# A change to a kernel

A Trainium2 kernel in Tile. Each change is traced through the code before it is run; then its result is given, and at the end why.

## The inputs

From the reference program:

~~~python
kernel_name = 'mk_adj_preln_d4_adj_64_105c52'
~~~

The reference program's inputs, by name, type and shape:

~~~text
x: float32 [3327, 64]
adj: float32 [3327, 3327]
L0_gnn_att_W: float32 [128, 1]
L0_gnn_att_b: float32 [1]
L1_gnn_weight: float32 [64, 64]
L1_gnn_bias: float32 [64]
L2_gnn_W_gat: float32 [64, 64]
L2_gnn_a_gat: float32 [128, 1]
L2_gnn_w_ih_e: float32 [192, 128]
L2_gnn_w_hh_e: float32 [192, 64]
L2_gnn_b_ih_e: float32 [192]
L2_gnn_b_hh_e: float32 [192]
L2_gnn_w_ih_n: float32 [192, 64]
L2_gnn_w_hh_n: float32 [192, 64]
L2_gnn_b_ih_n: float32 [192]
L2_gnn_b_hh_n: float32 [192]
L3_gnn_r: float32 [1]
L3_gnn_w_att: float32 [128, 1]
L3_gnn_b_att: float32 [1]
~~~

## The kernel

This version passes the check below. Parts that the changes do not touch are left out, as marked.

~~~python
import math
from contextlib import ExitStack
import concourse.bass as bass
import concourse.tile as tile
from concourse import mybir
from concourse.masks import make_identity
from concourse._compat import with_exitstack
F32 = mybir.dt.float32
BF = mybir.dt.bfloat16
F8 = mybir.dt.float8e4
AF = mybir.ActivationFunctionType
OP = mybir.AluOpType
AX = mybir.AxisListType
PSUM = bass.MemoryType.PSUM
N = 3327
P = 128
T = 26
NP = T * P
D = 64
BK = 416
LN2 = math.log(2.0)
MIN_NORM = 1e-15
CLIP = 1.0 - 1e-7
# ... lines 24 to 29 stand in the diff
    nc = tc.nc
    V, G, A, PE = nc.vector, nc.gpsimd, nc.scalar, nc.tensor
    const = ctx.enter_context(tc.tile_pool(name="const", bufs=1))
    ident = const.tile([P, P], F32, name="ident")
    make_identity(nc, ident)
    offdiag = const.tile([P, P], F32, name="offdiag")
    V.tensor_scalar(offdiag, ident, -1.0, 1.0, op0=OP.mult, op1=OP.add)
    ones_bf = const.tile([P, P], BF, name="ones_bf")
    V.memset(ones_bf, 1.0)
    def column(value, name):
        t = const.tile([P, 1], F32, name=name)
        V.memset(t, value)
        return t
    one_c = column(1.0, "one_c")
    tiny_c = column(1e-19, "tiny_c")
    nodes = const.tile([P, T], F32, name="nodes")
    V.memset(nodes, 1.0)
    G.affine_select(out=nodes, in_=nodes, pattern=[[-P, T]], compare_op=OP.is_gt, fill=0.0,
# ... lines 48 to 56 stand in the diff
    with nc.allow_non_contiguous_dma(reason="the diagonal"):
        nc.scalar.dma_start(dcol, bass.AP(tensor=adjT.tensor, offset=adjT.offset,
                                          ap=[[NP + 1, P], [P * (NP + 1), T], [1, 1]]))
    def wide(t, n=D):
        return t[:, :, None].to_broadcast([P, T, n])
    def bcast_rows(dram, n=1):
        return bass.AP(tensor=dram.tensor, offset=dram.offset, ap=[[0, P], [1, n]])
    def sqrt_(pool, src, name):
        s0 = pool.tile(list(src.shape), F32, name=name)
        rc = pool.tile(list(src.shape), F32, name=name + "_r")
        A.activation(s0, src, AF.Sqrt)
        V.reciprocal(rc, s0)
        V.tensor_mul(rc, rc, src)
        V.tensor_add(s0, s0, rc)
        V.tensor_scalar(s0, s0, 0.5, None, op0=OP.mult)
        return s0
    def norm_relu(pool, h, dst=None):
        s = pool.tile([P, T], F32, name="ln_s")
        V.reduce_sum(s, X, axis=AX.X)
        V.tensor_scalar(s, s, 1.0 / D, None, op0=OP.mult)
        V.tensor_sub(h, X, wide(s))
# ... lines 78 to 80 left out
        V.reduce_sum(v, sq, axis=AX.X)
        V.tensor_scalar(v, v, 1.0 / D, LN_EPS, op0=OP.mult, op1=OP.add)
        sd = sqrt_(pool, v, "ln_sd")
        V.reciprocal(sd, sd)
        V.tensor_mul(h, h, wide(sd))
        if dst is not None:
            h = h.rearrange("p (o k) d -> p o k d", o=2)
        V.tensor_scalar(h if dst is None else dst, h, 0.0, None, op0=OP.max)
    def to_columns(psum, dst, src, rows, post=None):
        for t0 in range(0, T, 4):
            n = min(4, T - t0)
            pt = psum.tile([P, 4 * P], F32, name="pt")
            for k in range(n):
                PE.transpose(pt[:rows, k * P:(k + 1) * P], src[:, t0 + k, :], ident)
            A.activation(dst[:, t0 * P:(t0 + n) * P], pt[:rows, :n * P], AF.Copy)
    def to_rows(psum, src, rows, use):
        per = 512 // rows
        for t0 in range(0, T, per):
            n = min(per, T - t0)
            pt = psum.tile([P, 512], F32, name="pt")
            for k in range(n):
                PE.transpose(pt[:, k * rows:(k + 1) * rows], src[:, (t0 + k) * P:(t0 + k + 1) * P],
                             ident[:rows, :rows])
            use(t0, n, pt[:, :n * rows].rearrange("p (t d) -> p t d", d=rows))
    def split3(pool, src, name):
# ... lines 106 to 108 left out
        for k in range(3):
# ... lines 110 to 113 left out
            parts.append(part)
        return parts
    def drop_diagonal(a, b, c0, w):
        lo, hi = max(b * P, c0), min((b + 1) * P, c0 + w)
        if lo < hi:
            s = a[:, lo - c0:hi - c0]
            G.tensor_tensor(s, s, offdiag[:, lo - b * P:hi - b * P], op=OP.mult,
                            **({"saturate": False} if a.dtype == F8 else {}))
    def move(tp, hs, x2, m, s, q, r, min_norm2, um, maxn2, isqc):
        def dot(a, b_, name):
            prod = tp.tile([P, T, D], F32, name="prod", bufs=2)
            V.tensor_mul(prod, a, b_)
            o = tp.tile([P, T], F32, name=name)
            V.reduce_sum(o, prod, axis=AX.X)
            return o
        def axpby(a, xx, b_, yy, name):
            o = tp.tile([P, T, D], F32, name=name)
            o2 = tp.tile([P, T, D], F32, name="prod", bufs=2)
            V.tensor_mul(o, xx, wide(a))
            V.tensor_mul(o2, yy, wide(b_))
            V.tensor_add(o, o, o2)
            return o
        ca = dot(hs, m, "ca")
        V.scalar_tensor_tensor(ca, ca, 2.0, s, op0=OP.mult, op1=OP.subtract)
        if q is not None:
            V.tensor_sub(ca, ca, q)
        bx = tp.tile([P, T], F32, name="bx")
        V.tensor_scalar(bx, x2, -1.0, 1.0, op0=OP.mult, op1=OP.add)
        vv = axpby(ca, hs, bx, m, "vv")
        f = tp.tile([P, T], F32, name="f")
        V.tensor_scalar(f, bx, MIN_NORM, None, op0=OP.max)
        th = tp.tile([P, T], F32, name="th")
        if r is None:
            V.tensor_mul(vv, vv, wide(f))
            p2 = dot(vv, vv, "p2")
            by = tp.tile([P, T], F32, name="by")
            V.tensor_scalar(by, p2, -1.0, 1.0, op0=OP.mult, op1=OP.add)
            g = tp.tile([P, T], F32, name="g")
            V.tensor_scalar(g, by, MIN_NORM, None, op0=OP.max)
            V.reciprocal(g, g)
            t = tp.tile([P, T], F32, name="t")
            V.tensor_scalar(t, x2, min_norm2, None, op0=OP.max)
            t = sqrt_(tp, t, "ts")
            V.tensor_mul(t, t, g)
            V.tensor_scalar(t, t, 1e-4, None, op0=OP.max)
            A.activation(th, t, AF.Tanh)
            V.reciprocal(t, t)
            V.tensor_mul(th, th, t)
            V.tensor_mul(th, th, g)
            second = tp.tile([P, T, D], F32, name="second")
            V.tensor_mul(second, hs, wide(th))
            point, p2, bp = vv, p2, by
        else:
            t = dot(vv, vv, "t")
            V.tensor_scalar(t, t, 1e-8, None, op0=OP.max)
            t = sqrt_(tp, t, "ts")
            V.reciprocal(f, f)
            V.scalar_tensor_tensor(t, f, um, t, op0=OP.mult, op1=OP.max)
            A.activation(th, t, AF.Tanh)
            V.reciprocal(t, t)
            V.tensor_mul(th, th, t)
            V.tensor_mul(vv, vv, wide(th))
            point, second, p2, bp = hs, vv, x2, bx
        y2 = dot(second, second, "y2")
        xy = dot(point, second, "xy")
        V.tensor_scalar(xy, xy, 2.0, 1.0, op0=OP.mult, op1=OP.add)
        a1 = tp.tile([P, T], F32, name="a1")
        V.tensor_add(a1, xy, y2)
        res = axpby(a1, point, bp, second, "res")
        V.tensor_mul(y2, y2, p2)
        V.tensor_add(y2, y2, xy)
        V.tensor_scalar(y2, y2, MIN_NORM, None, op0=OP.max)
        V.reciprocal(y2, y2)
        V.tensor_mul(res, res, wide(y2))
        n2 = dot(res, res, "n2")
        V.tensor_scalar(n2, n2, maxn2, None, op0=OP.max)
        n2 = sqrt_(tp, n2, "ns")
        V.reciprocal(n2, n2)
        V.tensor_scalar(n2, n2, 1.0 - 0.004, 1.0, op0=OP.mult, op1=OP.min)
        if isqc is not None:
            V.tensor_scalar(n2, n2, isqc, None, op0=OP.mult)
        V.tensor_mul(res, res, wide(n2))
        V.tensor_add(X, X, res)
    def hyperbolic_series(att, b_att, r, min_norm, min_norm2, ok, masks=None):
        W = 512
# ... lines 199 to 206 stand in the diff
            XT = pers.tile([P, NP], F32, name="XT")
            ET = pers.tile([D, NP], BF, name="ET")
            FT = pers.tile([D, NP], BF, name="FT")
# ... lines 210 to 218 stand in the diff
                bcol = tp.tile([P, 1], F32, name="bcol")
                nc.scalar.dma_start(bcol, bcast_rows(b_att))
                E = tp.tile([P, T, D], F32, name="E")
# ... lines 222 to 228 stand in the diff
                                base=-9, channel_multiplier=1)
                V.tensor_copy(pick, pick32)
                def both(t, k, n):
                    return t.rearrange("p t (g c) -> p t g c", g=2)[:, :, :, k:k + n]
                def twice(t):
                    return t[:, :, None, :].to_broadcast([P, T, 2, t.shape[-1]])
                def parts3(x_, name):
                    o = tp.tile([P, T, 3], F32, name=name)
                    lo = tp.tile([P, T], F32, name=name + "_r")
                    pb = tp.tile([P, T], BF, name=name + "_b")
                    for k in range(3):
                        V.tensor_copy(pb, x_ if k == 0 else lo)
                        V.tensor_copy(o[:, :, k], pb)
                        if k < 2:
                            V.tensor_sub(lo, x_ if k == 0 else lo, o[:, :, k])
                    return o
                H = tp.tile([P, T, D], F32, name="H")
                norm_relu(tp, H)
# ... lines 247 to 269 stand in the diff
                V.scalar_tensor_tensor(good, x2, X2_MIN, nodes, op0=OP.is_ge, op1=OP.mult)
                V.reduce_sum(ok, good, axis=AX.X)
                V.tensor_scalar(ia, x2, 1.0, None, op0=OP.subtract)
# ... lines 273 to 289 stand in the diff
                    V.tensor_copy(both(E, k, src.shape[-1]), twice(src))
                G.memset(both(E, 6, 3), 1.0)
                for k, src in ((0, p0), (3, hm0), (5, h0)):
# ... lines 293 to 315 stand in the diff
                    V.tensor_mul(sq, H, wlr[:, k, None, :].to_broadcast([P, T, D]))
                    V.reduce_sum(o, sq, axis=AX.X)
                    V.tensor_mul(o, o, z)
                V.tensor_scalar(right, right, bcol, None, op0=OP.add)
                pl = parts3(left, "pl")
                V.tensor_copy(F[:, :, 9:12], pl)
# ... lines 322 to 332 stand in the diff
                    V.tensor_copy(leftB[:, :n], Ll[:, 0, :n])
                    for b2 in range(T // 2):
                        if masks is None:
                            adj = wk.tile([P, 2, W], F32, name="adj", bufs=4)[:, :, :n]
                            nc.sync.dma_start(adj, adjT[2 * b2 * P:(2 * b2 + 2) * P, cs]
                                              .rearrange("(s p) i -> p s i", p=P))
                            for s in range(2):
                                drop_diagonal(adj[:, s, :], 2 * b2 + s, c0, n)
                        else:
                            adj = masks[b2][:, :, cs]
                        sig = wk.tile([P, 2, W], F32, name="sig")[:, :, :n]
                        for s in range(2):
                            A.activation(sig[:, s, :], leftB[:, :n], AF.Sigmoid,
# ... lines 346 to 359 stand in the diff
                        w = wk.tile([P, 2, W], F32, name="w")[:, :, :n]
# ... lines 361 to 393 stand in the diff
            pers = st.enter_context(tc.tile_pool(name="hy", bufs=1))
            rows = pers.tile([P, T, D + 2], F32, name="rows")
            LdT = pers.tile([D + 2, NP], F32, name="LdT")
            L2T = pers.tile([D + 2, NP], F32, name="L2T")
            RT = pers.tile([D + 2, NP], F32, name="RT")
            leftB = pers.tile([P, NP], F32, name="leftB")
            accT = pers.tile([D + 2, NP], F32, name="accT")
            right = pers.tile([P, T], F32, name="right")
            floor = pers.tile([P, 1], F32, name="floor")
            um = pers.tile([P, 1], F32, name="um")
            maxn2 = pers.tile([P, 1], F32, name="maxn2")
            lns = pers.tile([P, 1], F32, name="lns")
            lnb = pers.tile([P, 1], F32, name="lnb")
            isqc = None
            hs = rows[:, :, :D]
            x2 = rows[:, :, D]
            with tc.tile_pool(name="hyp", bufs=1) as tp, tc.tile_pool(name="hyps", bufs=2, space=PSUM) as ps:
                w_l = tp.tile([D, 1], F32, name="w_l")
                w_r = tp.tile([D, 1], F32, name="w_r")
# ... lines 413 to 418 left out
                H = tp.tile([P, T, D], F32, name="H")
                norm_relu(tp, H)
                sq = tp.tile([P, T, D], F32, name="sq")
                V.tensor_mul(sq, H, H)
                V.reduce_sum(x2, sq, axis=AX.X)
                V.memset(floor, 1e-7)
                V.memset(maxn2, min_norm2)
                if r is None:
                    V.memset(um, min_norm)
                    V.memset(lns, 1.0)
                    V.memset(lnb, 0.0)
                    V.tensor_copy(hs, H)
                else:
# ... lines 432 to 434 left out
                    V.reciprocal(cc, cc)
                    sqc = sqrt_(tp, cc, "sqc")
                    isqc = pers.tile([P, 1], F32, name="isqc")
                    V.reciprocal(isqc, sqc)
                    V.tensor_scalar(um, sqc, min_norm, None, op0=OP.mult)
                    V.tensor_mul(lns, cc, sqc)
                    V.tensor_scalar(lns, lns, 1.0, None, op0=OP.max)
                    V.reciprocal(lns, lns)
                    A.activation(lnb, lns, AF.Ln)
                    V.tensor_scalar(lnb, lnb, 0.5, None, op0=OP.mult)
                    V.tensor_scalar(maxn2, cc, min_norm2, None, op0=OP.mult)
                    V.tensor_max(floor, floor, maxn2)
                    V.tensor_scalar(hs, H, sqc, None, op0=OP.mult)
                    V.tensor_scalar(x2, x2, cc, None, op0=OP.mult)
                V.memset(rows[:, :, D + 1:], 1.0)
                rows2 = tp.tile([P, T, D + 2], F32, name="rows2")
                V.tensor_copy(rows2[:, :, :D], hs)
                V.memset(rows2[:, :, D:D + 1], 1.0)
                V.tensor_copy(rows2[:, :, D + 1], x2)
                z = tp.tile([P, T], F32, name="z")
                V.tensor_scalar(z, x2, floor, None, op0=OP.max)
                z = sqrt_(tp, z, "zs")
                zc = tp.tile([P, T], F32, name="zc")
                v = tp.tile([P, T], F32, name="zv")
                lu = tp.tile([P, T], F32, name="zlu")
                lv = tp.tile([P, T], F32, name="zlv")
                V.tensor_scalar(zc, z, CLIP, None, op0=OP.min)
                V.tensor_scalar(v, zc, -1.0, 1.0, op0=OP.mult, op1=OP.add)
                A.activation(lu, zc, AF.Ln, bias=one_c)
                A.activation(lv, v, AF.Ln)
                V.scalar_tensor_tensor(v, zc, 1.0, v, op0=OP.add, op1=OP.subtract)
                V.scalar_tensor_tensor(v, zc, 2.0, v, op0=OP.mult, op1=OP.subtract)
                V.tensor_sub(lu, lu, lv)
                V.tensor_add(lu, lu, v)
                V.reciprocal(z, z)
                V.scalar_tensor_tensor(z, lu, 0.5, z, op0=OP.mult, op1=OP.mult)
                xt = tp.tile([P, T, D], F32, name="xt")
                V.tensor_mul(xt, H, wide(z))
                to_columns(ps, LdT, rows, D + 2)
# ... lines 474 to 487 left out
                V.tensor_scalar(right, pr, bcol, None, op0=OP.add)
            with tc.tile_pool(name="hyadj", bufs=3) as ap, tc.tile_pool(name="hyw", bufs=2) as wk, \
                    tc.tile_pool(name="hyps", bufs=3, space=PSUM) as ps, \
                    tc.tile_pool(name="hyacc", bufs=1, space=PSUM) as pa, \
                    tc.manual_schedule(engines={mybir.EngineType.Activation}):
                for c in range(NP // W):
                    c0 = c * W
                    acc = [pa.tile([D + 2, BK], F32, name=f"acc{h}") for h in range(2)]
                    for b2 in range(T // 2):
                        adj = ap.tile([P, 2, W], F32, name="adj")
                        nc.sync.dma_start(adj, adjT[2 * b2 * P:(2 * b2 + 2) * P, c0:c0 + W]
                                          .rearrange("(s p) i -> p s i", p=P))
                        sig = wk.tile([P, 2, W], F32, name="sig")
                        for s in range(2):
                            b = 2 * b2 + s
                            drop_diagonal(adj[:, s, :], b, c0, W)
                            A.activation(sig[:, s, :], leftB[:, c0:c0 + W], AF.Sigmoid,
                                         bias=right[:, b:b + 1])
                        A.preload_act_table_set("natural_log_exp_and_others")
                        G.tensor_tensor(adj, adj, sig, op=OP.mult)
                        pair = []
                        for s in range(2):
                            b = 2 * b2 + s
                            dm = wk.tile([P, W], F32, name="dm")
                            df = wk.tile([P, W], F32, name="df")
                            for h in range(2):
                                cs = slice(c0 + h * BK, c0 + (h + 1) * BK)
                                hc = slice(h * BK, (h + 1) * BK)
# ... lines 516 to 519 left out
                                V.tensor_scalar(dm[:, hc], den, MIN_NORM, None, op0=OP.max)
                                V.scalar_tensor_tensor(df[:, hc], dm[:, hc], floor, dd,
                                                       op0=OP.mult, op1=OP.max)
                            p = wk.tile([P, W], F32, name="p")
                            G.tensor_tensor(p, dm, df, op=OP.mult)
                            y = wk.tile([P, W], F32, name="y")
                            A.activation(y, p, AF.Ln, bias=tiny_c, scale=lns)
                            A.activation(y, y, AF.Exp, bias=lnb, scale=-0.5)
                            q = wk.tile([P, W], F32, name="q")
                            A.activation(q, y, AF.Square)
                            G.tensor_tensor(q, q, p, op=OP.mult)
                            V.scalar_tensor_tensor(y, q, 3.0, y, op0=OP.subtract, op1=OP.mult)
                            z = wk.tile([P, W], F32, name="z")
                            V.tensor_mul(z, df, y)
                            V.tensor_scalar(z, z, -0.5, CLIP, op0=OP.mult, op1=OP.min)
                            v = wk.tile([P, W], F32, name="v")
                            V.tensor_scalar(v, z, -1.0, 1.0, op0=OP.mult, op1=OP.add)
                            pair.append((y, z, v))
                        A.preload_act_table_set("natural_log")
                        for s, (y, z, v) in enumerate(pair):
                            b = 2 * b2 + s
                            lu = wk.tile([P, W], F32, name="lu")
                            lv = wk.tile([P, W], F32, name="lv")
                            A.activation(lu, z, AF.Ln, bias=one_c)
                            A.activation(lv, v, AF.Ln)
                            V.scalar_tensor_tensor(v, z, 1.0, v, op0=OP.add, op1=OP.subtract)
                            V.scalar_tensor_tensor(v, z, 2.0, v, op0=OP.mult, op1=OP.subtract)
                            G.tensor_tensor(lu, lu, lv, op=OP.subtract)
                            G.tensor_tensor(lu, lu, v, op=OP.add)
                            V.tensor_mul(lu, lu, y)
                            w = wk.tile([P, W], F32, name="w")
                            V.scalar_tensor_tensor(w, lu, -0.25, adj[:, s, :], op0=OP.mult, op1=OP.mult)
                            for h in range(2):
                                PE.matmul(acc[h], rows[:, b, :], w[:, h * BK:(h + 1) * BK],
                                          start=(b == 0), stop=(b == T - 1))
                    for h in range(2):
                        A.activation(accT[:, c0 + h * BK:c0 + (h + 1) * BK], acc[h], AF.Copy)
            with tc.tile_pool(name="hye", bufs=1) as tp, tc.tile_pool(name="hyps", bufs=2, space=PSUM) as ps:
                M = tp.tile([P, T, D + 2], F32, name="M")
                to_rows(ps, accT, D + 2,
                        lambda t0, n, src: V.tensor_copy(M[:, t0:t0 + n, :], src))
                move(tp, hs, x2, M[:, :, :D], M[:, :, D + 1], M[:, :, D], r, min_norm2, um, maxn2, isqc)
    def decay_sum():
        W = 4 * BK
        K = 128.0
        with ExitStack() as st:
            pers = st.enter_context(tc.tile_pool(name="dc", bufs=1))
            outT = pers.tile([D, NP], F32, name="outT")
            after = pers.tile([P, P], BF, name="after")
            ebias = pers.tile([P, 1], F32, name="ebias")
            V.memset(ebias, -K * LN2)
            bias = pers.tile([D, 1], F32, name="bias")
            nc.scalar.dma_start(bias, bias1)
            with tc.tile_pool(name="dcp", bufs=1) as tp, tc.tile_pool(name="dcps", bufs=2, space=PSUM) as ps:
                tri = tp.tile([P, P], F32, name="tri")
                V.memset(tri, 1.0)
                G.affine_select(out=tri, in_=tri, pattern=[[-1, P]], compare_op=OP.is_gt, fill=0.0,
                                base=0, channel_multiplier=1)
                V.scalar_tensor_tensor(after, ident, -K, tri, op0=OP.mult, op1=OP.add)
                wt = tp.tile([D, D], F32, name="wt")
                nc.sync.dma_start(wt, w1)
                H = tp.tile([P, T, D], F32, name="H")
                norm_relu(tp, H)
                hT = tp.tile([D, NP], F32, name="hT")
                to_columns(ps, hT, H, D)
# ... lines 585 to 593 left out
            with tc.tile_pool(name="dcadj", bufs=4) as ap, tc.tile_pool(name="dcw", bufs=3) as wk, \
                    tc.tile_pool(name="dcps", bufs=2, space=PSUM) as ps, \
                    tc.tile_pool(name="dcacc", bufs=1, space=PSUM) as pa:
                for c in range(NP // W):
                    c0 = c * W
                    acc = [pa.tile([D, BK], F32, name=f"acc{h}") for h in range(4)]
                    S = None
                    for b in range(T - 1, -1, -1):
                        adj = ap.tile([P, W], F32, name="adj")
                        nc.sync.dma_start(adj, adjT[b * P:(b + 1) * P, c0:c0 + W])
                        mask = wk.tile([P, W], BF, name="mask")
                        V.tensor_scalar(mask, adj, 0.0, None, op0=OP.not_equal)
                        for g in range(2):
                            rk = ps.tile([P, 2, 512], F32, name="rk")
                            for h in range(2):
                                cs = slice((2 * g + h) * BK, (2 * g + h + 1) * BK)
                                PE.matmul(rk[:, h, :BK], after, mask[:, cs], start=True, stop=(S is None))
                                if S is not None:
                                    PE.matmul(rk[:, h, :BK], ones_bf, S[:, cs], start=False, stop=True)
                            e = wk.tile([P, 2, BK], F32, name="e")
                            A.activation(e, rk[:, :, :BK], AF.Exp, scale=-LN2, bias=ebias)
                            w = wk.tile([P, 2, BK], BF, name="w")
                            V.scalar_tensor_tensor(w, rk[:, :, :BK], 100.0 - K, e, op0=OP.is_lt, op1=OP.mult)
                            for h in range(2):
                                for k in range(3):
                                    PE.matmul(acc[2 * g + h], parts[k][:, b, :], w[:, h, :],
                                              start=(b == T - 1 and k == 0), stop=(b == 0 and k == 2))
                        if b:
                            S2 = wk.tile([P, W], BF, name="S")
                            if S is None:
                                G.tensor_copy(S2, mask)
                            else:
                                G.tensor_tensor(S2, S, mask, op=OP.add)
                            S = S2
                    for h in range(4):
                        A.activation(outT[:, c0 + h * BK:c0 + (h + 1) * BK], acc[h], AF.Identity, bias=bias)
            with tc.tile_pool(name="dcps", bufs=2, space=PSUM) as ps:
                to_rows(ps, outT, D, lambda t0, n, src: V.tensor_add(
                    X[:, t0:t0 + n, :], X[:, t0:t0 + n, :], src))
    def signed_gat():
        W = 2 * BK
        with ExitStack() as st:
            pers = st.enter_context(tc.tile_pool(name="gt", bufs=1))
            H = pers.tile([P, T, D], F32, name="H")
            hT = pers.tile([D, NP], F32, name="hT")
            ns = pers.tile([P, NP], F32, name="ns")
# ... lines 640 to 657 left out
            V.tensor_copy(swap[:, :D], ident[:, D:])
            V.tensor_copy(swap[:, D:], ident[:, :D])
            gru = {}
            for k, wi, wh, bi, bh, rows_ in (("e", wih_e, whh_e, bih_e, bhh_e, 2 * D),
# ... lines 662 to 665 left out
                bht = pers.tile([D, 3], F32, name="bh" + k)
# ... lines 667 to 670 left out
                nc.scalar.dma_start(bht, bh)
                V.tensor_add(brz, bit, bht)
                gru[k] = wit, wht, bit, bht, brz
            with tc.tile_pool(name="gtp", bufs=1) as tp, tc.tile_pool(name="gtps", bufs=2, space=PSUM) as ps:
                norm_relu(tp, H)
                to_columns(ps, hT, H, D)
                parts = split3(pers, H, "h3")
            with tc.tile_pool(name="gtadj", bufs=3) as ap, tc.tile_pool(name="gtw", bufs=3) as wk, \
                    tc.tile_pool(name="gtacc", bufs=1, space=PSUM) as pa:
                for c in range(NP // W):
                    c0 = c * W
                    pn, pc, pv = ([pa.tile([P, BK], F32, name=f"{n}{h}") for h in range(2)]
                                  for n in ("pn", "pc", "pv"))
                    for b in range(T):
# ... lines 685 to 688 left out
                        for k, (op, sign) in enumerate(((OP.is_gt, 1.0), (OP.is_lt, -1.0))):
                            mk = wk.tile([P, W], BF, name=f"mask{k}")
                            V.tensor_scalar(mk, adj, 0.0, None, op0=op)
                            masks.append(mk)
                            vl = wk.tile([P, W], F32, name=f"value{k}")
                            A.activation(vl, adj, AF.Relu, scale=sign)
                            values.append(vl)
                        for h in range(2):
                            cs = slice(h * BK, (h + 1) * BK)
                            first, last = b == 0, b == T - 1
                            for k in range(2):
                                o = slice(k * D, (k + 1) * D)
# ... lines 701 to 704 left out
                                PE.matmul(pv[h][o, :], H[:, b, :], values[k][:, cs], start=first, stop=last)
                    for h in range(2):
                        cs = slice(c0 + h * BK, c0 + (h + 1) * BK)
                        A.activation(ns[:, cs], pn[h], AF.Copy)
                        V.tensor_copy(cnt[:, cs], pc[h])
                        A.activation(val[:, cs], pv[h], AF.Copy)
            esT = pers.tile([D, NP], F32, name="esT")
            oT = pers.tile([D, NP], F32, name="oT")
            with tc.tile_pool(name="gte", bufs=2) as tp, tc.tile_pool(name="gtps", bufs=1, space=PSUM) as ps:
                for k in range(NP // BK):
                    cs = slice(k * BK, (k + 1) * BK)
                    def mm(lhsT, rhs, name, rows_=P):
# ... lines 717 to 719 left out
                        A.activation(t, o, AF.Copy)
                        return t
                    hp = mm(bd, ns[:, cs], "hp")
                    e1 = mm(a12, hp, "e1")
                    e2 = mm(swap, e1, "e2")
                    c1 = cnt[:, cs]
                    c2 = mm(swap, c1, "c2")
# ... lines 727 to 733 left out
                    for e in (e1, e2):
                        V.tensor_sub(e, e, mx)
                        A.activation(e, e, AF.Exp)
# ... lines 737 to 740 left out
                    V.reciprocal(mx, mx)
# ... lines 742 to 745 left out
                    A.activation(esT[:, cs], po, AF.Copy)
            with tc.tile_pool(name="gte", bufs=2) as tp, tc.tile_pool(name="gtps", bufs=2, space=PSUM) as ps:
                for k in range(NP // BK):
                    cs = slice(k * BK, (k + 1) * BK)
                    outs = []
                    for g, xin in (("e", ns[:, cs]), ("n", esT[:, cs])):
# ... lines 752 to 754 left out
                        for i, nm in enumerate(("pr", "pz")):
# ... lines 756 to 759 left out
                            A.activation(sg, pg, AF.Sigmoid, bias=brz[:, i:i + 1])
                            gate.append(sg)
# ... lines 762 to 766 left out
                        V.scalar_tensor_tensor(nn, ph, bht[:, 2:3], gate[0], op0=OP.add, op1=OP.mult)
                        V.tensor_add(nn, nn, pi)
                        A.activation(nn, nn, AF.Tanh, bias=bit[:, 2:3])
# ... lines 770 to 773 left out
                        outs.append(o)
                    V.tensor_add(oT[:, cs], outs[0], outs[1])
            with tc.tile_pool(name="gte", bufs=2) as tp, tc.tile_pool(name="gtps", bufs=2, space=PSUM) as ps:
                def use(t0, n, src):
                    o = tp.tile([P, 8, D], F32, name="o")
                    V.tensor_mul(o[:, :n, :], src, dcol[:, t0:t0 + n, None].to_broadcast([P, n, D]))
                    V.tensor_add(X[:, t0:t0 + n, :], X[:, t0:t0 + n, :], o[:, :n, :])
                to_rows(ps, oT, D, use)
    def to_pairs(psum, dst, src):
        for t0 in range(0, T // 2, 4):
            n = min(4, T // 2 - t0)
            pt = psum.tile([P, 4 * P], F32, name="pt")
            for k in range(n):
                t = t0 + k
                PE.transpose(pt[:, k * P:(k + 1) * P], src[:, t, :, :].rearrange("p o d -> p (o d)"), ident)
            A.activation(dst[:, t0 * P:(t0 + n) * P], pt[:, :n * P], AF.Copy)
    def from_pairs(psum, src, use):
        for t0 in range(0, T // 2, 4):
            n = min(4, T // 2 - t0)
            pt = psum.tile([P, 4, 2, D], F32, name="pt")
            for k in range(n):
                PE.transpose(pt[:, k, :, :], src[:, (t0 + k) * P:(t0 + k + 1) * P], ident)
            use(t0, n, pt[:, :n, :, :].rearrange("p t h d -> p h t d"))
    def plain_decay(masks, ok):
        W = NP // 4
        K = 200.0
        with ExitStack() as st:
            pers = st.enter_context(tc.tile_pool(name="pd", bufs=1))
            outP = pers.tile([P, 2 * W], F32, name="outP")
            after = pers.tile([P, P], BF, name="after")
# ... lines 804 to 807 left out
            bias = pers.tile([P, 1], F32, name="bias")
            nc.scalar.dma_start(bias[:D], bias1)
            nc.scalar.dma_start(bias[D:], bias1)
            with tc.tile_pool(name="pdp", bufs=1) as tp, tc.tile_pool(name="pdps", bufs=2, space=PSUM) as ps:
                tri = tp.tile([P, P], F32, name="tri")
                V.memset(tri, 1.0)
                G.affine_select(out=tri, in_=tri, pattern=[[-1, P]], compare_op=OP.is_gt, fill=0.0,
                                base=0, channel_multiplier=1)
                V.scalar_tensor_tensor(after, ident, -K, tri, op0=OP.mult, op1=OP.add)
# ... lines 817 to 819 left out
                H = tp.tile([P, T, D], F32, name="H")
# ... lines 821 to 832 left out
            with tc.tile_pool(name="pdw", bufs=3) as wk, tc.tile_pool(name="pdacc", bufs=1, space=PSUM) as pa:
                for c in range(2):
                    acc = [pa.tile([P, BK], F32, name=f"acc{h}") for h in range(2)]
# ... lines 836 to 870 left out
            with tc.tile_pool(name="pdps", bufs=2, space=PSUM) as ps:
                from_pairs(ps, outP, lambda t0, n, src: V.tensor_add(
                    X2[:, :, t0:t0 + n, :], X2[:, :, t0:t0 + n, :], src))
    def plain_gat(masks):
        HP = NP // 2
        C = HP // BK
        C2 = T // 2
        with ExitStack() as st:
            pers = st.enter_context(tc.tile_pool(name="pg", bufs=1))
            H = pers.tile([P, T // 2, 2, D], F32, name="H")
# ... lines 881 to 903 left out
            with tc.tile_pool(name="pgp", bufs=1) as tp, tc.tile_pool(name="pgps", bufs=2, space=PSUM) as ps:
# ... lines 905 to 907 left out
            with tc.tile_pool(name="pgacc", bufs=1, space=PSUM) as pa:
                acc = [pa.tile([P, BK], F32, name=f"acc{k}") for k in range(C)]
# ... lines 910 to 922 left out
            with tc.tile_pool(name="pge", bufs=2) as tp, tc.tile_pool(name="pgps", bufs=2, space=PSUM) as ps:
# ... lines 924 to 959 left out
            with tc.tile_pool(name="pge", bufs=2) as tp, tc.tile_pool(name="pgps", bufs=2, space=PSUM) as ps:
# ... lines 961 to 973 left out
    with tc.tile_pool(name="masks", bufs=1) as mp:
# ... lines 975 to 981 left out
    with tc.tile_pool(name="okps", bufs=1, space=PSUM) as ps:
        po = ps.tile([1, 3], F32, name="po")
        PE.matmul(po, one_c, ok, start=True, stop=True)
        V.reduce_sum(bad, po, axis=AX.X)
# ... lines 986 to 995 left out
def kernel(x, adj, L0_gnn_att_W, L0_gnn_att_b, L1_gnn_weight, L1_gnn_bias, L2_gnn_W_gat, L2_gnn_a_gat,
# ... lines 997 to 1017 left out
    for i, a in enumerate(given):
        a = np.ascontiguousarray(a)
        arrays[f"in_{i}"] = a
        args.append(nc.dram_tensor(f"in_{i}", a.shape, mybir.dt.from_np(a.dtype), kind="ExternalInput").ap())
    args.append(nc.dram_tensor("out_0", (NP, D), F32, kind="ExternalOutput").ap())
# ... lines 1023 to 1026 left out
~~~

## The check

Each version is built for the chip and then run in the instruction-level simulator with its race detector on. The run must end, and the outputs must be finite and agree with the reference within bounds. A version can fail by a data race, a semaphore race, a deadlock, NaN or inf, wrong values, a read of memory that it has not written, or a refusal by the build. The simulator fills memory that was never written with NaN and refuses most reads of bytes that still belong to an earlier tile. Tile gives a tile its slot at its first write; tiles of one tag take their slots in the order in which the code first writes them, while other ready work may be reordered; a deadlock over slots is found when the kernel is built.

## Change 1, to the kernel above

~~~diff
--- before.py
+++ after.py
@@ -24,6 +24,7 @@
 LN_EPS = 1e-5
 G0, G1, G2, G3 = -0.3851200397, -1.4315723663, 0.0289761757, 1.8129648238
 X2_MIN = 22.0
+ARTANH_CLIP = 0.5 * math.log((2.0 - 2.0 ** -23) * 2.0 ** 23)
 @with_exitstack
 def tile_gnn4(ctx: ExitStack, tc: tile.TileContext, x, adjT, att0, b0, w1, bias1, w_gat, a_gat,
               wih_e, whh_e, bih_e, bhh_e, wih_n, whh_n, bih_n, bhh_n, r3, att3, b3, out):
@@ -48,9 +49,6 @@
                     base=N, channel_multiplier=-1)
     k_c = column(1.0 - 2.0 * G1, "k_c")
     shift_c = column(G2 - G1, "shift_c")
-    halves = const.tile([P, D], F32, name="halves")
-    V.tensor_copy(halves[:D], ident[:D, :D])
-    V.tensor_copy(halves[D:], ident[D:, D:])
     X = const.tile([P, T, D], F32, name="X")
     X2 = X.rearrange("p (h t) d -> p h t d", h=2)
     dcol = const.tile([P, T], F32, name="dcol")
@@ -199,8 +197,7 @@
         NF = 12
         with ExitStack() as st:
             pers = st.enter_context(tc.tile_pool(name="hs", bufs=1))
-            rows = pers.tile([P, T, D], F32, name="rows")
-            rows0 = pers.tile([P, T, 32], F32, name="rows0")
+            rows = pers.tile([P, T, D + 1], F32, name="rows")
             hs = pers.tile([P, T, D], F32, name="hs")
             x2 = pers.tile([P, T], F32, name="x2")
             ia = pers.tile([P, T], F32, name="ia")
@@ -210,9 +207,10 @@
             pick = pers.tile([NF, P], BF, name="pick")
             right = pers.tile([P, T], F32, name="right")
             M = pers.tile([P, T, D + 1], F32, name="M")
+            root = pers.tile([P, T], F32, name="root")
             maxn2 = pers.tile([P, 1], F32, name="maxn2")
             um = pers.tile([P, 1], F32, name="um")
-            isqc = None
+            isqc = pers.tile([P, 1], F32, name="isqc")
             with tc.tile_pool(name="hsp", bufs=1) as tp, tc.tile_pool(name="hsps", bufs=2, space=PSUM) as ps:
                 wlr = tp.tile([P, 2, D], F32, name="wlr")
                 nc.sync.dma_start(wlr, bcast_rows(att, 2 * D).rearrange("p (k d) -> p k d", k=2))
@@ -222,7 +220,6 @@
                 F = tp.tile([P, T, D], F32, name="F")
                 G.memset(E, 0.0)
                 G.memset(F, 0.0)
-                G.memset(rows0, 0.0)
                 pick32 = tp.tile([NF, P], F32, name="pick32")
                 G.memset(pick32, 1.0)
                 G.affine_select(out=pick32, in_=pick32, pattern=[[0, P]], compare_op=OP.is_ge, fill=0.0,
@@ -247,23 +244,19 @@
                 sq = tp.tile([P, T, D], F32, name="ln_sq")
                 V.tensor_mul(sq, H, H)
                 V.reduce_sum(x2, sq, axis=AX.X)
-                floor = tp.tile([P, 1], F32, name="floor")
-                V.memset(floor, 1e-7)
                 V.memset(maxn2, min_norm2)
                 if r is None:
-                    V.memset(um, min_norm)
-                    V.tensor_copy(hs, H)
+                    V.memset(isqc, 1.0)
+                    A.activation(hs, H, AF.Copy)
                 else:
                     cc = tp.tile([P, 1], F32, name="cc")
                     nc.scalar.dma_start(cc, bcast_rows(r))
                     V.tensor_mul(cc, cc, cc)
                     V.reciprocal(cc, cc)
                     sqc = sqrt_(tp, cc, "sqc")
-                    isqc = pers.tile([P, 1], F32, name="isqc")
                     V.reciprocal(isqc, sqc)
-                    V.tensor_scalar(um, sqc, min_norm, None, op0=OP.mult)
+                    V.tensor_scalar(um, sqc, min_norm / MIN_NORM, None, op0=OP.mult)
                     V.tensor_scalar(maxn2, cc, min_norm2, None, op0=OP.mult)
-                    V.tensor_max(floor, floor, maxn2)
                     V.tensor_scalar(hs, H, sqc, None, op0=OP.mult)
                     V.tensor_scalar(x2, x2, cc, None, op0=OP.mult)
                 good = tp.tile([P, T], F32, name="good")
@@ -273,17 +266,16 @@
                 V.reciprocal(ia, ia)
                 ia2 = tp.tile([P, T], F32, name="ia2")
                 V.tensor_scalar(ia2, ia, 2.0, None, op0=OP.mult)
-                V.tensor_mul(rows, hs, wide(ia2))
-                x0 = tp.tile([P, T], F32, name="x0")
+                V.tensor_mul(rows[:, :, :D], hs, wide(ia2))
+                x0 = rows[:, :, D]
                 V.scalar_tensor_tensor(x0, x2, 1.0, ia, op0=OP.add, op1=OP.mult)
                 for t0 in range(0, T, 4):
                     n = min(4, T - t0)
                     pt = ps.tile([P, 4 * P], F32, name="pt")
                     for k in range(n):
-                        PE.transpose(pt[:D, k * P:(k + 1) * P], rows[:, t0 + k, :], ident)
-                        PE.matmul(pt[D:, k * P:(k + 1) * P], rows[:, t0 + k, :], ident, start=True, stop=True)
+                        PE.transpose(pt[:D, k * P:(k + 1) * P], rows[:, t0 + k, :D], ident)
+                        PE.matmul(pt[D:, k * P:(k + 1) * P], rows[:, t0 + k, :D], ident, start=True, stop=True)
                     A.activation(XT[:, t0 * P:(t0 + n) * P], pt[:, :n * P], AF.Copy)
-                V.tensor_copy(rows0[:, :, 0], x0)
                 p0 = parts3(x0, "p0")
                 h0, hm0, m0, l0 = p0[:, :, 0:1], p0[:, :, 0:2], p0[:, :, 1:2], p0[:, :, 2:3]
                 for k, src in ((0, h0.to_broadcast([P, T, 3])), (3, m0.to_broadcast([P, T, 2])), (5, l0)):
@@ -293,23 +285,12 @@
                     V.tensor_scalar(both(F, k, src.shape[-1]), twice(src), -1.0, None, op0=OP.mult)
                 k0 = parts3(k_c.to_broadcast([P, T]), "k0")
                 V.tensor_copy(both(F, 6, 3), twice(k0))
+                V.tensor_scalar(root, x2, 1.0, None, op0=OP.max)
+                root_ = sqrt_(tp, root, "zs")
+                V.tensor_copy(root, root_)
                 z = tp.tile([P, T], F32, name="z")
-                V.tensor_scalar(z, x2, floor, None, op0=OP.max)
-                z = sqrt_(tp, z, "zs")
-                zc = tp.tile([P, T], F32, name="zc")
-                v = tp.tile([P, T], F32, name="zv")
-                lu = tp.tile([P, T], F32, name="zlu")
-                lv = tp.tile([P, T], F32, name="zlv")
-                V.tensor_scalar(zc, z, CLIP, None, op0=OP.min)
-                V.tensor_scalar(v, zc, -1.0, 1.0, op0=OP.mult, op1=OP.add)
-                A.activation(lu, zc, AF.Ln, bias=one_c)
-                A.activation(lv, v, AF.Ln)
-                V.scalar_tensor_tensor(v, zc, 1.0, v, op0=OP.add, op1=OP.subtract)
-                V.scalar_tensor_tensor(v, zc, 2.0, v, op0=OP.mult, op1=OP.subtract)
-                V.tensor_sub(lu, lu, lv)
-                V.tensor_add(lu, lu, v)
-                V.reciprocal(z, z)
-                V.scalar_tensor_tensor(z, lu, 0.5, z, op0=OP.mult, op1=OP.mult)
+                V.reciprocal(z, root)
+                V.tensor_scalar(z, z, ARTANH_CLIP, None, op0=OP.mult)
                 left = tp.tile([P, T], F32, name="left")
                 for k, o in ((0, left), (1, right)):
                     sq = tp.tile([P, T, D], F32, name="ln_sq")
@@ -322,11 +303,11 @@
                 for dst, src in ((ET, E), (FT, F)):
                     to_columns(ps, dst, src, D)
             with tc.tile_pool(name="hsw", bufs=3) as wk, tc.tile_pool(name="hsps", bufs=3, space=PSUM) as ps, \
-                    tc.tile_pool(name="hsacc", bufs=1, space=PSUM) as pa:
+                    tc.tile_pool(name="hsacc", bufs=2, space=PSUM) as pa:
                 for c0 in range(0, NP, W):
                     n = min(W, NP - c0)
                     cs = slice(c0, c0 + n)
-                    accs = [pa.tile([P, W], F32, name=f"acc{k}") for k in range(2)]
+                    acc = pa.tile([D + 1, W], F32, name="acc")
                     Ll = ps.tile([P, 2, W], F32, name="L")
                     PE.matmul(Ll[:, 0, :n], pick, FT[:NF, cs], start=True, stop=True)
                     leftB = wk.tile([P, W], F32, name="leftB", bufs=2)
@@ -346,14 +327,13 @@
                                          bias=right[:, 2 * b2 + s:2 * b2 + s + 1])
                         G.tensor_tensor(sig, adj, sig, op=OP.mult)
                         L = ps.tile([P, 2, W], F32, name="L")[:, :, :n]
+                        blocks = [slice((2 * b2 + s) * P, (2 * b2 + s + 1) * P) for s in range(2)]
                         for s in range(2):
-                            q, e = slice(s * D, (s + 1) * D), slice(s * 32, s * 32 + 9)
-                            b = slice((2 * b2 + s) * P, (2 * b2 + s + 1) * P)
-                            PE.matmul(L[:, s, :], XT[q, b], XT[q, cs], start=True, stop=False)
+                            q = slice(s * D, (s + 1) * D)
+                            PE.matmul(L[:, s, :], XT[q, blocks[s]], XT[q, cs], start=True, stop=False)
                         for s in range(2):
-                            q, e = slice(s * D, (s + 1) * D), slice(s * 32, s * 32 + 9)
-                            b = slice((2 * b2 + s) * P, (2 * b2 + s + 1) * P)
-                            PE.matmul(L[:, s, :], ET[e, b], FT[e, cs], start=False, stop=True)
+                            e = slice(s * 32, s * 32 + 9)
+                            PE.matmul(L[:, s, :], ET[e, blocks[s]], FT[e, cs], start=False, stop=True)
                         y = wk.tile([P, 2, W], F32, name="y", bufs=2)[:, :, :n]
                         A.activation(y, L, AF.Square, scale=-0.5, bias=shift_c)
                         V.scalar_tensor_tensor(L, y, G3, L, op0=OP.add, op1=OP.mult)
@@ -361,33 +341,119 @@
                         V.tensor_mul(w, L, sig)
                         for s in range(2):
                             b = 2 * b2 + s
-                            PE.matmul(accs[0][s * D:(s + 1) * D, :n], rows[:, b, :], w[:, s, :],
-                                      start=b2 == 0, stop=b2 == T // 2 - 1)
-                        for s in range(2):
-                            b = 2 * b2 + s
-                            g = b % 4 * 32
-                            PE.matmul(accs[1][g:g + 32, :n], rows0[:, b, :], w[:, s, :],
-                                      start=b < 4, stop=b >= T - 4)
-                    sums = []
-                    for k in range(2):
-                        a = wk.tile([P, W], F32, name=f"sum{k}", bufs=1)
-                        A.activation(a[:, :n], accs[k][:, :n], AF.Copy)
-                        sums.append(a)
+                            PE.matmul(acc[:, :n], rows[:, b, :], w[:, s, :], start=b == 0, stop=b == T - 1)
+                    a = wk.tile([D + 1, W], F32, name="sum", bufs=2)
+                    A.activation(a[:, :n], acc[:, :n], AF.Copy)
                     t0, nt = c0 // P, n // P
                     Lm = ps.tile([P, 2, W], F32, name="L")[:, 0, :nt * (D + 1)].rearrange(
                         "p (t d) -> p t d", d=D + 1)
                     for k in range(nt):
-                        PE.matmul(Lm[:, k, :D], sums[0][:, k * P:(k + 1) * P], halves, start=True, stop=True)
-                        PE.matmul(Lm[:, k, D:], sums[1][:, k * P:(k + 1) * P], one_c, start=True, stop=True)
-                    V.tensor_copy(M[:, t0:t0 + nt, :], Lm)
+                        PE.transpose(Lm[:, k, :], a[:, k * P:(k + 1) * P], ident[:D + 1, :D + 1])
+                    A.activation(M[:, t0:t0 + nt, :], Lm, AF.Copy)
             with tc.tile_pool(name="hse", bufs=1) as tp:
-                V.tensor_scalar(ia, ia, -0.5 * G0, None, op0=OP.mult)
-                sq0 = tp.tile([P, T], F32, name="sq0")
-                V.tensor_mul(sq0, M[:, :, D], ia)
-                V.tensor_scalar(ia, ia, 0.5, None, op0=OP.mult)
-                m = tp.tile([P, T, D], F32, name="m")
-                V.tensor_mul(m, M[:, :, :D], wide(ia))
-                move(tp, hs, x2, m, sq0, None, r, min_norm2, um, maxn2, isqc)
+                def new(name):
+                    return tp.tile([P, T], F32, name=name)
+                def mul(name, a, b):
+                    o = new(name)
+                    V.tensor_mul(o, a, b)
+                    return o
+                def dot(a, b, name):
+                    prod = tp.tile([P, T, D], F32, name="prod", bufs=2)
+                    V.tensor_mul(prod, a, b)
+                    o = new(name)
+                    V.reduce_sum(o, prod, axis=AX.X)
+                    return o
+                k1 = new("k1")
+                V.tensor_scalar(k1, ia, -0.25 * G0, None, op0=OP.mult)
+                Mx = M[:, :, :D]
+                hm = dot(hs, Mx, "hm")
+                mm = dot(Mx, Mx, "mm")
+                V.tensor_mul(hm, hm, k1)
+                V.tensor_mul(mm, mm, k1)
+                V.tensor_mul(mm, mm, k1)
+                ca = mul("ca", M[:, :, D], k1)
+                V.tensor_sub(ca, hm, ca)
+                V.tensor_scalar(ca, ca, 2.0, None, op0=OP.mult)
+                bx = new("bx")
+                V.tensor_scalar(bx, x2, -1.0, 1.0, op0=OP.mult, op1=OP.add)
+                cx, bh = mul("cx", ca, x2), mul("bh", bx, hm)
+                vh = new("vh")
+                V.tensor_add(vh, cx, bh)
+                v2 = mul("v2", ca, cx)
+                V.scalar_tensor_tensor(bh, ca, 2.0, bh, op0=OP.mult, op1=OP.mult)
+                V.tensor_add(v2, v2, bh)
+                bb = mul("bb", bx, bx)
+                V.tensor_mul(bb, bb, mm)
+                V.tensor_add(v2, v2, bb)
+                th = new("th")
+                t = new("t")
+                if r is None:
+                    f = MIN_NORM
+                    p2 = new("p2")
+                    V.tensor_scalar(p2, v2, f * f, None, op0=OP.mult)
+                    by, g = new("by"), new("g")
+                    V.tensor_scalar(by, p2, -1.0, 1.0, op0=OP.mult, op1=OP.add)
+                    V.tensor_scalar(g, by, MIN_NORM, None, op0=OP.max)
+                    V.reciprocal(g, g)
+                    V.tensor_mul(t, root, g)
+                    A.activation(th, t, AF.Tanh)
+                    V.reciprocal(t, t)
+                    V.tensor_mul(th, th, t)
+                    V.tensor_mul(th, th, g)
+                    y2 = mul("y2", th, th)
+                    V.tensor_mul(y2, y2, x2)
+                    V.scalar_tensor_tensor(vh, vh, f, th, op0=OP.mult, op1=OP.mult)
+                else:
+                    V.tensor_scalar(t, v2, 1e-8, None, op0=OP.max)
+                    t = sqrt_(tp, t, "ts")
+                    V.tensor_scalar(t, t, um, None, op0=OP.max)
+                    A.activation(th, t, AF.Tanh)
+                    V.reciprocal(t, t)
+                    V.tensor_mul(th, th, t)
+                    y2 = mul("y2", th, th)
+                    V.tensor_mul(y2, y2, v2)
+                    V.tensor_mul(vh, vh, th)
+                    p2 = x2
+                V.tensor_scalar(vh, vh, 2.0, 1.0, op0=OP.mult, op1=OP.add)
+                a1 = new("a1")
+                V.tensor_add(a1, vh, y2)
+                V.tensor_mul(y2, y2, p2)
+                V.tensor_add(y2, y2, vh)
+                V.tensor_scalar(y2, y2, MIN_NORM, None, op0=OP.max)
+                V.reciprocal(y2, y2)
+                ah, am = new("ah"), new("am")
+                if r is None:
+                    V.tensor_scalar(a1, a1, f, None, op0=OP.mult)
+                    V.tensor_mul(ah, a1, ca)
+                    V.tensor_mul(am, a1, bx)
+                    V.tensor_mul(by, by, th)
+                    V.tensor_add(ah, ah, by)
+                else:
+                    V.tensor_mul(th, th, bx)
+                    V.tensor_mul(ah, th, ca)
+                    V.tensor_mul(am, th, bx)
+                    V.tensor_add(ah, ah, a1)
+                V.tensor_mul(ah, ah, y2)
+                V.tensor_mul(am, am, y2)
+                n2 = mul("n2", ah, x2)
+                V.scalar_tensor_tensor(hm, hm, 2.0, am, op0=OP.mult, op1=OP.mult)
+                V.tensor_add(n2, n2, hm)
+                V.tensor_mul(n2, n2, ah)
+                V.tensor_mul(mm, mm, am)
+                V.tensor_mul(mm, mm, am)
+                V.tensor_add(n2, n2, mm)
+                V.tensor_scalar(n2, n2, maxn2, None, op0=OP.max)
+                n2 = sqrt_(tp, n2, "ns")
+                V.reciprocal(n2, n2)
+                V.tensor_scalar(n2, n2, 1.0 - 0.004, 1.0, op0=OP.mult, op1=OP.min)
+                V.tensor_scalar(n2, n2, isqc, None, op0=OP.mult)
+                V.tensor_mul(ah, ah, n2)
+                V.tensor_mul(am, am, n2)
+                V.tensor_mul(am, am, k1)
+                for a, b in ((hs, ah), (Mx, am)):
+                    prod = tp.tile([P, T, D], F32, name="prod", bufs=2)
+                    V.tensor_mul(prod, a, wide(b))
+                    V.tensor_add(X, X, prod)
     def hyperbolic(att, b_att, r, min_norm, min_norm2):
         W = 2 * BK
         with ExitStack() as st:
~~~

### Trace

1. Hunks in order.
- Constants: adds `ARTANH_CLIP`, a Python float.
- Const pool: removes `halves`.
- `hs` pool: `rows` grows to [128, 26, 65], `rows0` goes, `root` is added, `isqc` always exists, and `um` keeps its tile.
- Setup: the `rows0` memset and `floor` go; `isqc` is memset or computed; `hs` is copied on ScalarE; `um` is rescaled.
- `x0` becomes `rows[:, :, D]`; transposes read `rows[..., :D]`.
- The artanh block becomes `root`, a reciprocal and a constant.
- Main loop: `accs` (two banks) becomes one `acc` [65, 512] with bufs=2; `sum` has bufs=2; the final matmuls become transposes.
- Tail: `move` is replaced by algebra on [128, 26] coefficients.

2. PSUM space. `L` is [128, 2, 512] fp32, 4096 B, two banks, with bufs=3: six banks. `acc` is 512 × 4 = 2048 B, one bank, bufs=2: two banks. The sum is eight of eight. The setup pool closes earlier. It fits.

3. SBUF. `rows` takes 26·65·4 = 6760 B in place of 6656 + 3328. The old sums took 2 × 2048 B and the new ones take the same. The tail drops the [P, T, D] tiles `m`, `vv`, `second` and `res` for small 104 B tiles. Growth is nowhere significant.

4. Are all 65 columns of `rows` written before PE reads them? `V.tensor_mul(rows[:, :, :D], hs, wide(ia2))` writes 64, and `scalar_tensor_tensor(x0, x2, 1.0, ia, ...)` writes column 64. `parts3(x0, ...)` reads the same strided view. Both writes come before the main loop, and the tile dependencies carry them. Closed.

5. Accumulation trips. At b2=0, s=0, b=0: `start=b == 0` clears the bank and overwrites columns :n over 65 partitions. At s=1, b=1, it adds. At b2=6, b is 12 and 13, both adding. At b2=12, b=25 gives stop. The Trainium skill's PSUM page says a first_mm clears the bank over the quadrants it writes. Here 65 partitions touch three quadrants, and no other group lives in that bank. Unlike the old split, there is only one start per chunk, so no group can lose its bits.

6. Chunks: c0=0, n=512, nt=4; c0=1536, n=512, t0=12; c0=3072, n=256, t0=24, nt=2. `Lm` holds 4·65 = 260 fp32 values, 1040 B, inside bank 0 of its slot. The transpose takes [65, 128] with `ident[:65, :65]` and yields [128, 65], matching `Lm[:, k, :]`. In the last chunk, k=1 reads columns 128:256 of `a`, all written by `A.activation(a[:, :n], acc[:, :n], AF.Copy)`. M covers tiles 0–25 fully. Later transposes clear bits but not earlier data.

7. Can the slots close a cycle? `Ll` is written first, then read into `leftB`. Each `L` ends at `V.tensor_mul(w, L, sig)`. `Lm` takes a slot after the last `L` and waits only on earlier ones. The next chunk's `acc` uses the other buffer; the third reuses the first after its Copy. `sum` is released by the transposes. No backward wait appears.

8. Left over names. `floor`, `x0` tile, `zc`, `lv` and `rows0` have no remaining reader in the series function. `halves` has no remaining use in printed lines; parts of `plain_decay` and `plain_gat` are left out, so a use there cannot be excluded. With r None `um` is neither written nor read: its sole reader is in the else branch. `f` and `by` are used only under `r is None`. `isqc` is written on both branches.

9. The artanh constant. For real nodes x2 ≥ 22 is what `good` counts, so z ≥ 4.69 and the old `zc` was always CLIP. In fp32, CLIP rounds to 1 − 2^-23, so v = 2^-23 and artanh = 0.5·ln((2 − 2^-23)·2^23), exactly the new constant. The two correction lines gave v = (zc+1) − v, then 2zc − v; 1+zc is 2 − 2^-23, minus 2^-23 is 2 − 2^-22, and 2zc is 2 − 2^-22, so about zero. Dividing by `root` gives the same z. Padding has x2=0, root=1 and H=0 with r None, so the products are 0 there.

10. Coefficients k1 and ca. Formerly m = Mx·(−0.25·G0·ia) and s = M_D·(−0.5·G0·ia). Now k1 = −0.25·G0·ia, s = 2·k1·M_D, and ca = 2(hm − k1·M_D), which equals 2·hm − s. `mm` gets k1 twice. Correct.

11. v = ca·hs + bx·m. `vh` = ca·x2 + bx·hm is taken before `bh` is overwritten. `v2` = ca²·x2 + 2·ca·bx·hm + bx²·mm. All terms match. For r None the old f = max(1−x2, 1e-15) is 1e-15 since 1−x2 ≤ −21; the new one uses that constant. p2 = v2·1e-30 stays negligible, by is 1, g is 1.

12. r None result: ah = a1·f·ca + by·th, am = a1·f·bx, y2 = th²·x2, xy = f·th·vh. These match `point=vv`, `second=hs·th`. The dropped `max 1e-4` is idle, as root ≥ 1. Padding with hs=0 and M=0 gives zero.

13. r given: old floor was um/f with f=1e-15, and now `min_norm / MIN_NORM` is folded in. `th` is multiplied by bx, then ah = th·ca + a1 and am = th·bx = bx²·th_old. `y2` used the old th before that line. Correct.

14. Norm: n2 = ah(ah·x2 + 2·hm·am) + mm·am². It matches |ah·hs + am·m|². Could cancellation turn it negative or v2 negative? Before each sqrt stands a max, with `maxn2` or 1e-8, so no NaN. How large is the lost accuracy? For a neighbour near the node itself, ca·hs and bx·m cancel, but v2 is then small and enters through y2 next to terms of order 1. For r None it is scaled by 1e-30. The remaining error should be a modest multiple of 1e-7; the numeric bound is not printed.

15. Final add: `am` gets k1 once and multiplies raw `Mx`; `ah` multiplies `hs`; both went through n2·isqc. The `prod` tag is allocated four times over two slots, each read in full before reuse. Legality: PSUM is touched only by PE, ScalarE and VectorE, with fp32 writes.

16. Ranking: no definite fault. The riskiest new access is the 65-column accumulation followed by the `Lm` transposes, closed by the single start at b == 0 and the full `a[:, :n]` copy. Residual risks are the rounding of the expanded norms and an unseen use of `halves`. The forecast is a pass.

Verdict before the run: it passes the check (chance of passing: 86 in 100).

### Result

The version passed the check. It also gave the right result on a Trainium2 chip.

## Why change 1 passed

A near version produced NaN or inf:

~~~text
NonfiniteError: zs_r_250 has 1 nonfinite elements, 0.030048076923076924%
~~~

From that version to this one:

~~~diff
--- before.py
+++ after.py
@@ -286,5 +286,6 @@
                 k0 = parts3(k_c.to_broadcast([P, T]), "k0")
                 V.tensor_copy(both(F, 6, 3), twice(k0))
-                root_ = sqrt_(tp, x2, "zs")
+                V.tensor_scalar(root, x2, 1.0, None, op0=OP.max)
+                root_ = sqrt_(tp, root, "zs")
                 V.tensor_copy(root, root_)
                 z = tp.tile([P, T], F32, name="z")
~~~

`V.tensor_scalar(root, x2, 1.0, None, op0=OP.max)` keeps the square root's input away from zero. With `N = 3327` and 26 · 128 = 3328 rows, one padding row remains. Its `H`, and so its `x2`, is 0; this is likely, as the load of `x` is left out.

`sqrt_` runs `V.reciprocal(rc, s0)` after `AF.Sqrt`. The near version called `sqrt_(tp, x2, "zs")`, so `s0` is 0 and `rc`, named `zs_r`, becomes inf. The message names `zs_r_250` with 1 nonfinite element; 1/3328 is 0.030048 %, exactly the padding row.

The old `floor` of 1e-7 protected this place, and the change removes it. The new clamp replaces it and gives `root` = 1 there, so the later `V.reciprocal(z, root)` and, where `r is None`, the tail's `V.tensor_mul(t, root, g)` before `V.reciprocal(t, t)` stay finite. On counted nodes `x2` is at least 22, so a clamp at 1.0 alters nothing. The rule comes from the code and the message: a reciprocal needs a nonzero input on all 3328 rows, padding included.

Had the inf gone on, rc · 0 is NaN and would reach `right` and the sums, since a zero in `adj` does not cancel NaN (not run).

The trace in hindsight. The forecast was right. Step 9 decided the real risk with "Padding has x2=0, root=1", but never named the reciprocal of zero that the clamp prevents; step 14 credits only `maxn2` and 1e-8.

Step 11 is false for one row: "is 1e-15 since 1−x2 ≤ −21"; on the padding row 1−x2 is 1, so the old f was 1. It is harmless there if `M` and `hs` are zero, as step 12 assumes from left-out input lines. Step 13 takes f=1e-15 for every row in the same way, which also fails on any row whose `x2` is 0.

The pass settles two doubts: the unseen use of `halves` in step 8, and the rounding in step 14, whose "modest multiple of 1e-7" was a guess.

To carry over. When a change removes a floor before a square root whose helper also takes a reciprocal, evaluate the new input on the padding row as well as on real nodes.
